# A change to a kernel

A Trainium2 kernel in raw Bass. Each change is traced through the code before it is run; then its result is given, and at the end why.

## The inputs

From the reference program:

~~~python
kernel_name = 'mk_gnn_ffn_d2_gnn_r8_2d706c'
~~~

The reference program's inputs, by name, type and shape:

~~~text
x: float32 [1536, 512]
src: int32 [49152]
dst: int32 [49152]
L0_gnn_img_feats: float32 [64, 36, 1024]
L0_gnn_Wf: float32 [512, 256]
L0_gnn_bf: float32 [256]
L0_gnn_Wi: float32 [1024, 256]
L0_gnn_bi: float32 [256]
L0_gnn_Wa: float32 [256, 1]
L0_gnn_ba: float32 [1]
L0_gnn_Wn: float32 [512, 512]
L0_gnn_bn: float32 [512]
L0_gnn_Wim: float32 [1024, 512]
L0_gnn_bim: float32 [512]
L0_gnn_Wap: float32 [1024, 512]
L0_gnn_bap: float32 [512]
L0_ffn_router_w: float32 [512, 8]
L0_ffn_w1: float32 [8, 512, 256]
L0_ffn_b1: float32 [8, 256]
L0_ffn_w2: float32 [8, 256, 512]
L0_ffn_b2: float32 [8, 512]
L0_ffn_gamma: float32 [8, 512]
L0_ffn_beta: float32 [8, 512]
L1_gnn_w_self: float32 [512, 512]
L1_gnn_w_neigh: float32 [512, 512]
L1_gnn_bias: float32 [512]
L1_gnn_gamma: float32 [512]
L1_gnn_beta: float32 [512]
~~~

## The kernel

This version passes the check below. Parts that the changes do not touch are left out, as marked.

~~~python
from contextlib import ExitStack
import concourse.bass as bass
from concourse import mybir
ALU = mybir.AluOpType
ACT = mybir.ActivationFunctionType
F32 = mybir.dt.float32
F32R = mybir.dt.float32r
BF16 = mybir.dt.bfloat16
I32 = mybir.dt.int32
U32 = mybir.dt.uint32
U16 = mybir.dt.uint16
I16 = mybir.dt.int16
AX_X = mybir.AxisListType.X
P = 128
RSQRT_MAGIC = 1597463007.0
TOPK = 2
EXACT = 4096
GNN_EPS = 1e-5
EXPERT_EPS = 1e-6
def gnn_moe_kernel(nc, x, src, dst, img, wf, bf, wi, bi, wa, ba, wn, bn, wim, bim, wap, bap,
                   router, w1, b1, w2, b2, ffn_gamma, ffn_beta,
                   w_self, w_neigh, l1_bias, l1_gamma, l1_beta, out, xf_dram, y_dram):
    N, D = x.shape
    NB = N // P
    DC = D // P
    NJ = N // 512
    JB = 512 // P
    EC = src.shape[1]
    KI, R = img.shape[1], img.shape[2]
    PJ = wf.shape[1]
    PC = PJ // P
    NE, F = w1.shape[0], w1.shape[2]
    FC = F // P
    NCH = (N * TOPK + NE * (P - 1)) // P
    SW = 32
    LOGIT_BANKS = (0, 1, 6)
    L1_BANKS = (0, 1, 7, 2, 3, 4, 5, 6)
    GC = 4
    EG = EC // GC
    WIN = 24
    XG = 3
    GB = NB // XG
    OB = 3
    L1_GROUPS = ((0, 3), (3, 6), (6, 9), (9, 11), (11, 12))
    assert 3 * EG == 8 * R and R % 3 == 0 and PC == 2 and NCH <= SW and D == 512 and N % 512 == 0 and NCH == 31
    with ExitStack() as ctx:
        def sb(name, shape, dt=F32):
            return ctx.enter_context(nc.sbuf_tensor(name, shape, dt))
        def sem(name):
            return ctx.enter_context(nc.semaphore(name))
        ps = ctx.enter_context(nc.psum_tensor("ps", [P, 8, 512], F32))
        AX = 0
        AW = AX + NB * D
        AH = AW + NE * DC * F
        AT = AH + NB * D
        AN = AT + NB * D
        def beneath(name, start, size):
            with ExitStack() as place:
                if start:
                    place.enter_context(nc.sbuf_tensor(name + "_before", [P, start], F32))
                return place.enter_context(nc.sbuf_tensor(name, [P, size], F32R))
# ... lines 62 to 65 left out
        def at(start, size):
            return arena[:, start:start + size]
        x_sb = at(AX, NB * D).rearrange("p (b d) -> p b d", b=NB)
        xn = at(AN, NB * D).rearrange("p (b d) -> p b d", b=NB)
        xT = at(AT, NB * D).rearrange("p (c n) -> p c n", c=DC)
        hT = at(AH, NB * D).rearrange("p (c n) -> p c n", c=DC)
        node_proj = at(AX, PC * N).rearrange("p (m n) -> p m n", m=PC)
# ... lines 73 to 76 left out
        wf_sb = at(AW, DC * PJ).rearrange("p (k n) -> p k n", k=DC)
# ... lines 78 to 88 left out
        xn3 = at(AW, NB * D).rearrange("p (b d) -> p b d", b=NB)
# ... lines 90 to 94 left out
        dst_f = work[:, 480:480 + EC]
# ... lines 96 to 103 left out
        OC = 2 * GC
        WW = NB * WIN
        def pair_rows(start, n):
            return at(start, n * OC // 2).bitcast(I16).rearrange("p (n c) -> p n c", c=OC)
# ... lines 108 to 145 left out
        ident = sb("ident", [P, P])
        ones_bf = sb("ones_bf", [P, P], BF16)
        before_bf = sb("before_bf", [P, P], BF16)
        row0 = sb("row0", [P, P])
        lo_16 = sb("lo_16", [P, EC], I16)
        win_16 = sb("win_16", [P, EC], I16)
        base_f = sb("base_f", [P, EG])
        base_i = sb("base_i", [P, EG], I32)
        outside = sb("outside", [P, 2])
        outside_bf = sb("outside_bf", [P, 1], BF16)
        loose = sb("loose", [P, 1], I32)
# ... lines 157 to 164 left out
        bfi = sb("bfi", [P, 2, PC])
        bfi_sum = sb("bfi_sum", [P, PC])
        wa_sb = sb("wa_sb", [P, PC])
        ba_sb = sb("ba_sb", [P, 1])
# ... lines 169 to 171 left out
        img_bias = sb("img_bias", [P, PC, R])
        img_ctx = work[:, 4608:4608 + D]
# ... lines 174 to 222 left out
        img_in = sem("img_in")
        attw_in = sem("attw_in")
# ... lines 225 to 231 left out
        consts_ready = sem("consts_ready")
# ... lines 233 to 238 left out
        edges_f = sem("edges_f")
        base_ps = sem("base_ps")
        outside_ready = sem("outside_ready")
        outside_ps = sem("outside_ps")
        loose_ready = sem("loose_ready")
# ... lines 244 to 249 left out
        scales_ready = sem("scales_ready")
        xn_ready = sem("xn_ready")
        tr_ps = sem("tr_ps")
        tr_sb = sem("tr_sb")
        img_ps = sem("img_ps")
        img_bias_ready = sem("img_bias_ready")
        img_ctx_ready = sem("img_ctx_ready")
        proj_ps = sem("proj_ps")
        proj_sb = sem("proj_sb")
# ... lines 259 to 281 left out
        lo_ready = sem("lo_ready")
# ... lines 283 to 328 left out
        TR_X, TR_H1, TR_ATT = 0, NB, 2 * NB
        TR_XF = TR_ATT + NJ
        TR_GATE = TR_XF + NB
        TR_X3 = TR_GATE + NJ
# ... lines 333 to 335 left out
        @block.sync
        def _(sp):
            sp.dma_start(src_i, src).then_inc(edges_in, 16)
            sp.dma_start(dst_i, dst).then_inc(edges_in, 16)
            for g in range(XG):
                sp.dma_start(x_sb[:, g * GB:(g + 1) * GB, :], xb_dram[:, g * GB:(g + 1) * GB, :]).then_inc(x_in[g], 16)
            sp.dma_start(img_sb[:], img).then_inc(img_in, 16)
            sp.dma_start(bfi[:, 0, :], bf).then_inc(img_in, 16)
            sp.dma_start(bfi[:, 1, :], bi).then_inc(img_in, 16)
            sp.dma_start(wi_sb, wi.rearrange("(k p) n -> p k n", p=P)).then_inc(img_in, 16)
            sp.dma_start(wim_sb, wim.rearrange("(k p) n -> p k n", p=P)).then_inc(img_in, 16)
            sp.dma_start(wf_sb, wf.rearrange("(k p) n -> p k n", p=P)).then_inc(attw_in, 16)
            sp.dma_start(wa_sb[:], wa).then_inc(attw_in, 16)
            sp.dma_start(ba_sb[:], ba.partition_broadcast(P)).then_inc(attw_in, 16)
            sp.dma_start(wn_sb, wn.rearrange("(k p) n -> p k n", p=P)).then_inc(gnnw_in, 16)
            sp.dma_start(wap_sb, wap.rearrange("(k p) n -> p k n", p=P)).then_inc(gnnw_in, 16)
            sp.dma_start(bn_sb[:], bn).then_inc(gnnw_in, 16)
            sp.dma_start(bim_sb[:], bim).then_inc(gnnw_in, 16)
            sp.dma_start(row_bias[:], bap.partition_broadcast(P)).then_inc(gnnw_in, 16)
            sp.dma_start(rw_sb[:], router.rearrange("(k p) n -> p k n", p=P)).then_inc(gnnw_in, 16)
            sp.dma_start(beta_sb[:], ffn_beta).then_inc(gnnw_in, 16)
            sp.wait_ge(agg_ps, DC * NJ)
            for g in range(XG):
                sp.dma_start(x_sb[:, g * GB:(g + 1) * GB, :], xb_dram[:, g * GB:(g + 1) * GB, :]).then_inc(
                    x_again[g], 16)
            sp.wait_ge(out_ps, NB)
            sp.dma_start(w1_sb.rearrange("p (e k f) -> p e k f", e=NE, k=DC),
                         w1.rearrange("e (k p) f -> p e k f", p=P)).then_inc(w1_in, 16)
            w2v = w2_sb.rearrange("p (e k d) -> p e k d", e=NE, k=FC)
            w2d = w2.rearrange("e (k p) d -> p e k d", p=P)
            sp.dma_start(w2v[:, 0:w2_cut], w2d[:, 0:w2_cut]).then_inc(w2_in, 16)
            sp.wait_ge(xn_ready, 2 * NB)
            sp.dma_start(xf_dram.rearrange("(b p) d -> p b d", p=P), xn).then_inc(xf_out, 16)
            sp.wait_ge(router_ps, 1)
            sp.dma_start(w2v[:, w2_cut:NE], w2d[:, w2_cut:NE]).then_inc(w2_in, 16)
            sp.dma_start(b1_row, b1.partition_broadcast(P)).then_inc(ffn_rows_in, 16)
            sp.wait_ge(xf_out, 16)
            sp.dma_start(b2_row, b2.partition_broadcast(P)).then_inc(ffn_rows_in, 16)
            sp.dma_start(gamma_row, ffn_gamma.partition_broadcast(P)).then_inc(ffn_rows_in, 16)
            def store(j, b):
                sp.wait_ge(yg_ready, j + 1)
                sp.dma_start(y_dram[bass.ds(j * P, P), :], yu[:, b, :]).then_inc(y_out[b], 16)
            with sp.Fori(0, NCH - 1, 2) as j:
                store(j, 0)
                store(j + 1, 1)
            store(NCH - 1, 0)
            sp.wait_ge(hid_ps, NCH)
            sp.dma_start(ws_sb, w_self.rearrange("(k p) n -> p k n", p=P)).then_inc(l1w_in, 16)
            sp.dma_start(row_bias[:], l1_bias.partition_broadcast(P)).then_inc(l1w_in, 16)
            sp.wait_ge(xs_ps, NCH)
            sp.wait_ge(xb_ready, NCH)
            sp.dma_start(l1g_row, l1_gamma.partition_broadcast(P)).then_inc(l1w_in, 16)
            sp.dma_start(l1b_row, l1_beta.partition_broadcast(P)).then_inc(l1w_in, 16)
            sp.wait_ge(agg_ps, 2 * DC * NJ)
            sp.dma_start(wg_sb, w_neigh.rearrange("(k p) n -> p k n", p=P)).then_inc(wg_in, 16)
            for b in range(NB):
                sp.wait_ge(fin_ready, b + 1)
                sp.dma_start(out_dram[:, b, :], x_sb[:, b, :]).then_inc(out_done, 16)
            sp.wait_ge(out_done, 16 * NB)
            for i in range(2):
                sp.wait_ge(y_out[i], 16 * ((NCH + 1 - i) // 2))
        @block.gpsimd
        def _(pool):
            pool.memset(ident[:], 0.0).then_inc(pool_order, 1)
            pool.memset(before_bf[:], 0.0).then_inc(pool_order, 1)
            pool.memset(row0[:], 0.0).then_inc(pool_order, 1)
            pool.wait_ge(pool_order, 3)
            pool.memset(row0[0:1, :], 1.0).then_inc(consts_ready, 1)
            pool.affine_select(out=ident[:], in_=ident[:], compare_op=ALU.not_equal, fill=1.0, base=0,
                               pattern=[[-1, P]], channel_multiplier=1).then_inc(consts_ready, 1)
            pool.affine_select(out=before_bf[:], in_=before_bf[:], compare_op=ALU.is_ge, fill=1.0, base=0,
                               pattern=[[-1, P]], channel_multiplier=1).then_inc(consts_ready, 1)
# ... lines 408 to 414 left out
            def sum_third(i):
                pool.wait_ge(scaled_sb, 3 * i + 3)
                pool.tensor_tensor(tanh_t[2][:, 1, :], tanh_t[2][:, 1, :], wa_sb[:, 1:2].to_broadcast([P, N]),
                                   ALU.mult).then_inc(third_scaled, 1)
                pool.wait_ge(third_scaled, i + 1)
                pool.tensor_tensor(tanh_t[2][:, 1, :], tanh_t[2][:, 1, :], tanh_t[2][:, 0, :],
                                   ALU.add).then_inc(third_ready, 1)
            with pool.Fori(0, R // 3) as i:
                sum_third(i)
            def gather(j):
                if j == 0:
                    pool.wait_ge(tok_ready, 2)
                    pool.wait_ge(xf_out, 16)
                    pool.wait_ge(beta_ps, NB)
                if j >= 2:
                    pool.wait_ge(xs_ps, j - 1)
                    pool.wait_ge(xb_ready, j - 1)
                pool.indirect_dma_start(out=xs[:, j % 2, :], out_offset=None, in_=xf_dram,
                                        in_offset=bass.IndirectOffsetOnAxis(tok[:, j:j + 1], 0)
                                        ).then_inc(xs_in[j % 2], 16)
            def scale(j):
                e = pool.value_load(chunk_e[0:1, j:j + 1], min_val=0, max_val=NE - 1)
                pool.wait_ge(yu_ready, j + 1)
                pool.tensor_tensor(yu[:, j % 2, :], yu[:, j % 2, :], gamma_row[:, bass.ds(e * D, D)],
                                   ALU.mult).then_inc(yg_ready, 1)
# ... lines 440 to 463 left out
            for b in range(NB):
                pool.wait_ge(hi_ready, b + 1)
                pool.wait_ge(tr_ps, TR_X3 + b + 1)
                pool.tensor_tensor(rows_lo[1][:, b, :], xn3[:, b, :], rows_hi[:, b, :].bitcast(F32),
                                   ALU.subtract).then_inc(lo_ready, 1)
            pool.wait_ge(l1w_in, 64)
            def add_beta(g0, g1):
                for b in range(g0, g1):
                    pool.wait_ge(gamma_done, b + 1)
                    pool.tensor_tensor(xn[:, b, :], xn[:, b, :], l1b_row, ALU.add).then_inc(beta_done, 1)
            def add_last(n):
                pool.wait_ge(alu_ready, n + 1)
                for b in range(*L1_GROUPS[n]):
                    pool.tensor_tensor(x_sb[:, b, :], x_sb[:, b, :], xn[:, b, :], ALU.add).then_inc(fin_ready, 1)
            for n, (g0, g1) in enumerate(L1_GROUPS):
                add_beta(g0, g1)
                if n > 0:
                    add_last(n - 1)
            add_last(len(L1_GROUPS) - 1)
        @block.tensor
        def _(pe):
            mm = nc.tensor.matmul
            pe.wait_ge(img_in, 80)
            for m in range(PC):
                for k in range(KI):
                    last = mm(ps[:, 0, m * R:(m + 1) * R], wi_sb[:, k, m * P:(m + 1) * P], img_sb[:, k, :],
                              start=(k == 0), stop=(k == KI - 1))
            last.then_inc(img_ps, 1)
            for k in range(KI):
                last = mm(ps[0:R, 1, :], img_sb[:, k, :], wim_sb[:, k, :], start=(k == 0), stop=(k == KI - 1))
            last.then_inc(img_ps, 1)
            def turn(t, pieces):
                if t >= 2:
                    pe.wait_ge(tr_sb, t - 1)
                if TR_H1 + 2 <= t < TR_ATT + 2:
                    pe.wait_ge(lo_ready, t - TR_H1 - 1)
                for to, fr in pieces:
                    last = nc.tensor.transpose(to, fr, ident[0:fr.shape[0], 0:fr.shape[0]])
                last.then_inc(tr_ps, 1)
            def turn_rows(t0, rows, ready, n0):
                for b in range(NB):
                    pe.wait_ge(ready, n0 + b + 1)
                    bank = ps[:, 6 + (t0 + b) % 2, :]
                    turn(t0 + b, [(bank[:, c * P:(c + 1) * P], rows[:, b, c * P:(c + 1) * P]) for c in range(DC)])
            pe.wait_ge(consts_ready, 9)
            turn_rows(TR_X, xn, xn_ready, 0)
            pe.wait_ge(edges_f, 1)
            pe.wait_ge(img_bias_ready, 1)
            mm(ps[:, 0, 0:EG], row0[:], dst_f[:, 0:EC:GC], start=True, stop=True).then_inc(base_ps, 1)
            pe.wait_ge(attw_in, 48)
            pe.wait_ge(tr_sb, TR_X + NB)
            for t in range(PC * NJ):
                m, j = t // NJ, t % NJ
                if t >= 4:
                    pe.wait_ge(proj_sb, t - 3)
                for k in range(DC):
                    last = mm(ps[:, 2 + t % 4, :], wf_sb[:, k, m * P:(m + 1) * P], xT[:, k, j * 512:(j + 1) * 512],
                              start=(k == 0), stop=(k == DC - 1))
                last.then_inc(proj_ps, 1)
            pe.wait_ge(outside_ready, 1)
            pe.wait_ge(img_ctx_ready, 1)
            mm(ps[:, 1, 0:1], ones_bf[:], outside_bf[:], start=True, stop=True).then_inc(outside_ps, 1)
            pe.wait_ge(loose_ready, 1)
            pe.wait_ge(proj_sb, PC * NJ)
            pe.wait_ge(logits_zero, 1)
            def logits_region(i, u):
                if u < 2:
                    pe.wait_ge(sum_ready, 2 * i + (u + 1))
                else:
                    pe.wait_ge(third_ready, i + 1)
                for j in range(NJ):
                    last = mm(ps[0:R, LOGIT_BANKS[j], :], region_col[:, u, :], tanh_t[u][:, 1, j * 512:(j + 1) * 512],
                              start=False, stop=True, skip_group_check=True)
                last.then_inc(att_ps, 1)
            def window_chunk(g, pair, q):
                if q % OC == 0:
                    pe.wait_ge(win_oh, pair + 1)
                if q % GC == 0:
                    pe.wait_ge(win_bank_free, g + 1)
                last = mm(ps[:, 2 + (q // GC) % 4, 0:WW], oh_lo[q // OC][:, :, q % OC],
                          oh_win[q // OC][:, :, q % OC], start=(q % GC == 0), stop=(q % GC == GC - 1))
                if q % GC == GC - 1:
                    last.then_inc(win_ps, 1)
# ... lines 547 to 551 left out
            def count_chunk(k, c, b, start, stop):
                pe.wait_ge(edge_oh, k * EC + c + 1)
                for s in range(2):
                    for j in range(NJ):
                        last = mm(ps[:, 2 + s * NJ + j, :], oh_src[:, b, s * P:(s + 1) * P],
                                  oh_dst[:, b, j * 512:(j + 1) * 512], start=start, stop=stop)
                last.then_inc(edge_oh_used, 1)
            pe.wait_ge(loose_ready, 1)
            n_loose = pe.value_load(loose[0:1, 0:1], min_val=0, max_val=P)
            with pe.If(n_loose > 0):
                pe.wait_ge(win_bank_free, EG + 4)
                pe.wait_ge(logits_sb, NJ)
                for k in range(NB // 2):
# ... lines 565 to 577 left out
            pe.wait_ge(gnnw_in, 112)
            pe.wait_ge(win_bank_free, EG + 4)
            for t in range(DC * NJ):
                j, m = t // DC, t % DC
# ... lines 582 to 599 left out
            def add_rest(layer, j):
                for s in range(NB):
                    n = (layer * NJ + j) * NB + s
                    pe.wait_ge(rest_ready, n + 1)
                    if layer == 0:
                        pe.wait_ge(lo_ready, s + 1)
                    else:
                        pe.wait_ge(lo_ready, NB + s + 1)
                        mm(ps[:, 6 + j % 2, :], ones_r, cf_rest[:, n % 2, :], start=False, stop=False)
                    for m in range(DC):
# ... lines 610 to 613 left out
            def aggregate(layer):
                for j in range(NJ):
                    if layer == 1:
                        if j < 2:
                            pe.wait_ge(tr_sb, TR_X3 + NB)
                        else:
                            pe.wait_ge(deg_read, j - 1)
                    for m in range(DC):
                        t = (layer * NJ + j) * DC + m
                        if t >= 6 and (layer == 0 or j * DC + m >= 6):
                            pe.wait_ge(agg_sb, t - 5)
                    for s in range(NB):
                        n = (layer * NJ + j) * NB + s
                        if s == NB - 1:
                            with pe.If(n_over > 0):
                                add_rest(layer, j)
                        pe.wait_ge(cf_ready, n + 1)
                        if j == 0:
                            pe.wait_ge(lo_ready, layer * NB + s + 1)
                        for m in range(DC):
                            bank = ps[:, (j * DC + m) % 6, :]
                            mm(bank, rows_hi[:, s, m * P:(m + 1) * P], cf[:, n % 3, :], start=(s == 0), stop=False)
                            last = mm(bank, rows_lo[layer][:, s, m * P:(m + 1) * P], cf[:, n % 3, :], start=False,
                                      stop=(layer == 1 and s == NB - 1))
                            if layer == 1 and s == NB - 1:
                                last.then_inc(agg_ps, 1)
                        if layer == 1:
                            last = mm(ps[:, 6 + j % 2, :], ones_r, cf[:, n % 3, :], start=(s == 0),
                                      stop=(s == NB - 1))
                        last.then_inc(cf_used, 1)
                    if layer == 0:
                        for m in range(DC):
                            mm(ps[:, (j * DC + m) % 6, :], img_ctx[0:R, m * P:(m + 1) * P],
                               attT[0:R, j * 512:(j + 1) * 512], start=False, stop=True).then_inc(agg_ps, 1)
            pe.wait_ge(tr_sb, TR_ATT + NJ)
            aggregate(0)
            def turn_group(g):
                for b in range(g * OB, (g + 1) * OB):
                    pe.wait_ge(xn_ready, NB + b + 1)
                    bank = ps[:, 6 + (TR_XF + b) % 2, :]
                    turn(TR_XF + b, [(bank[:, c * P:(c + 1) * P], xn[:, b, c * P:(c + 1) * P]) for c in range(DC)])
            def route_group(g):
                for b in range(g * OB, (g + 1) * OB):
                    pe.wait_ge(tr_sb, TR_XF + b + 1)
                    for k in range(DC):
                        last = mm(ps[:, 4, b * NE:(b + 1) * NE], xT[:, k, b * P:(b + 1) * P], rw_sb[:, k, :],
                                  start=(k == 0), stop=(k == DC - 1))
                return last
# ... lines 662 to 674 left out
            turn_group(NB // OB - 1)
            route_group(NB // OB - 1).then_inc(router_ps, 1)
            pe.wait_ge(sel_ready, 1)
            for s in range(NB):
# ... lines 679 to 689 left out
            for j in range(NJ):
                bank = ps[0:NE, 6 + (TR_GATE + j) % 2, :]
                turn(TR_GATE + j, [(bank[:, i * P:(i + 1) * P], gate_w[:, 0, j * JB + i, :]) for i in range(JB)])
            pe.wait_ge(tr_sb, TR_GATE + NJ)
            for b in range(NB):
                if b >= 2:
                    pe.wait_ge(beta_read, b - 1)
                mm(ps[:, 4 + b % 2, :], gate_T[0:NE, b * P:(b + 1) * P], beta_sb[:], start=True,
                   stop=True).then_inc(beta_ps, 1)
            pe.wait_ge(w1_in, 16)
            pe.wait_ge(w2_in, 32)
            pe.wait_ge(tok_ready, 2)
            pe.wait_ge(beta_read, NB)
            def turn_tokens(j, b, half, free):
                pe.wait_ge(xs_in[b], 16 * (half + 1))
                if free is not None:
                    pe.wait_ge(xs_T, free)
                for c in range(DC):
                    last = nc.tensor.transpose(ps[:, 4 + b, c * P:(c + 1) * P], xs[:, b, c * P:(c + 1) * P], ident[:])
                last.then_inc(xs_ps, 1)
            def expert_of(j):
                return pe.value_load(chunk_e[0:1, bass.ds(j, 1)], min_val=0, max_val=NE - 1)
            def hidden(j, b, free):
                e = expert_of(j)
                pe.wait_ge(xs_T, j + 1)
                if free is not None:
                    pe.wait_ge(hid_sb, free)
                for k in range(DC):
                    last = mm(ps[:, b, 0:F], xsT[:, b, k, :], w1_sb[:, bass.ds(e * (DC * F) + k * F, F)],
                              start=(k == 0), stop=(k == DC - 1))
                last.then_inc(hid_ps, 1)
            def turn_hidden(j, b, free):
                pe.wait_ge(hid_sb, j + 1)
                if free is not None:
                    pe.wait_ge(hidT_sb, free)
                for c in range(FC):
                    last = nc.tensor.transpose(ps[:, 6 + b, c * P:(c + 1) * P], hb[:, b, c * P:(c + 1) * P], ident[:])
                last.then_inc(hidT_ps, 1)
            def expert_out(j, b, free):
                e = expert_of(j)
                pe.wait_ge(hidT_sb, j + 1)
                if free is not None:
                    pe.wait_ge(yt_ready, free)
                for k in range(FC):
                    last = mm(ps[:, 2 + b, :], hbT[:, b, k, :], w2_sb[:, bass.ds(e * (FC * D) + k * D, D)],
                              start=(k == 0), stop=(k == FC - 1))
                last.then_inc(y_ps, 1)
            def expert_step(n, u, half, more=True):
                hidden(n + u, u % 2, n + (u - 1))
                if more:
                    turn_tokens(n + (u + 1), 1 - u % 2, half, n + u)
                expert_out(n + (u - 1), 1 - u % 2, n + (u - 2) if u > 1 else None)
                turn_hidden(n + u, u % 2, n + (u - 1))
# ... lines 743 to 748 left out
            with pe.Fori(0, (NCH - 5) // 2) as i:
                expert_step(2 * i, 3, i + 2)
                expert_step(2 * i, 4, i + 2)
            expert_step(NCH - 5, 3, NCH // 2)
            expert_step(NCH - 5, 4, 0, more=False)
            expert_out(NCH - 1, 0, NCH - 2)
            turn_rows(TR_X3, xn3, xn_ready, 2 * NB)
            pe.wait_ge(yt_ready, NCH)
            pe.wait_ge(ones_r_ready, 1)
            aggregate(1)
            pe.wait_ge(l1w_in, 64)
            def own(b):
                if b >= 8:
                    pe.wait_ge(l1_read, b - 7)
                elif L1_BANKS[b] in (6, 7):
                    pe.wait_ge(deg_read, NJ - L1_BANKS[b] % 2)
                elif b > 1:
                    pe.wait_ge(agg_sb, 2 * DC * NJ - 5 + L1_BANKS[b])
                for k in range(DC):
                    mm(ps[:, L1_BANKS[b % 8], :], xT[:, k, b * P:(b + 1) * P], ws_sb[:, k, :], start=(k == 0),
                       stop=False)
# ... lines 770 to 773 left out
            for b in range(NB):
                pe.wait_ge(mean_ready, DC * (b // JB + 1))
                for k in range(DC):
                    last = mm(ps[:, L1_BANKS[b % 8], :], hT[:, k, b * P:(b + 1) * P], wg_sb[:, k, :],
# ... lines 778 to 782 left out
        def _(act):
            def evac(to, fr):
                return nc.scalar.activation(to, fr, ACT.Copy)
            def apply_norm(to, fr, b):
                return nc.scalar.activation(to[:, b, :], fr[:, b, :], ACT.Identity, bias=shift[:, b:b + 1],
                                            scale=rstd[:, b:b + 1])
            def turned_out(t0, b, to):
                act.wait_ge(tr_ps, t0 + b + 1)
                evac(to, ps[:, 6 + (t0 + b) % 2, :].rearrange("p (c n) -> p c n", c=DC)).then_inc(tr_sb, 1)
            for g in range(XG):
                act.wait_ge(scales_ready, g + 1)
                for b in range(g * GB, (g + 1) * GB):
                    apply_norm(xn, x_sb, b).then_inc(xn_ready, 1)
                if g == 0:
                    act.wait_ge(img_ps, 2)
                    evac(img_ctx[0:R, :], ps[0:R, 1, :]).then_inc(img_ctx_ready, 1)
                for b in range(g * GB, (g + 1) * GB):
                    turned_out(TR_X, b, xT[:, :, b * P:(b + 1) * P])
            for t in range(PC * NJ):
                m, j = t // NJ, t % NJ
                act.wait_ge(proj_ps, t + 1)
                evac(node_proj[:, m, j * 512:(j + 1) * 512], ps[:, 2 + t % 4, :]).then_inc(proj_sb, 1)
            act.wait_ge(img_bias_ready, 1)
            act.wait_ge(proj_sb, PC * NJ)
            def tanh_region(r, u, before):
                def tanh(m):
                    return nc.scalar.activation(tanh_t[u][:, m, :], node_proj[:, m, :], ACT.Tanh,
                                                bias=img_bias[:, m, bass.ds(r, 1)])
                if before is not None:
                    if u < 2:
                        act.wait_ge(sum_ready, 2 * before + (u + 1))
                    else:
                        act.wait_ge(third_ready, before + 1)
                tanh(0).then_inc(tanh_sb, 1)
                act.wait_ge(tanh_sb, r + 1)
                nc.scalar.activation(tanh_t[u][:, 0, :], tanh_t[u][:, 0, :], ACT.Copy, scale=wa_sb[:, 0:1])
                if before is not None:
                    act.wait_ge(att_ps, 3 * before + (u + 1))
                tanh(1).then_inc(scaled_sb, 1)
# ... lines 822 to 827 left out
            for j in range(NJ):
                evac(logits_T[0:R, j * 512:(j + 1) * 512], ps[0:R, LOGIT_BANKS[j], :]).then_inc(logits_sb, 1)
            def h1_tile(t):
                j, m = t // DC, t % DC
                act.wait_ge(h1_ps, t + 1)
                nc.scalar.activation(hT[:, m, j * 512:(j + 1) * 512], ps[:, 2 + t % 4, :], ACT.Identity,
                                     bias=bn_sb[:, m:m + 1]).then_inc(h1_sb, 1)
# ... lines 835 to 843 left out
            for j in range(NJ):
                t = TR_ATT + j
                act.wait_ge(tr_ps, t + 1)
                evac(attT[0:R, j * 512:(j + 1) * 512], ps[0:R, 6 + t % 2, :]).then_inc(tr_sb, 1)
            for t in range(DC * NJ):
                j, m = t // DC, t % DC
# ... lines 850 to 852 left out
            for g in range(NB // OB):
                act.wait_ge(scales_ready, XG + g + 1)
                for b in range(g * OB, (g + 1) * OB):
                    apply_norm(xn, x_sb, b).then_inc(xn_ready, 1)
                for b in range(g * OB, (g + 1) * OB):
                    turned_out(TR_XF, b, xT[:, :, b * P:(b + 1) * P])
# ... lines 859 to 864 left out
            def tokens_out(j, b, free):
                act.wait_ge(xs_ps, j + 1)
                if free is not None:
                    act.wait_ge(hid_ps, free)
                evac(xsT[:, b], ps[:, 4 + b, :].rearrange("p (c n) -> p c n", c=DC)).then_inc(xs_T, 1)
            def hidden_out(j, b, free):
                act.wait_ge(hidT_ps, j + 1)
                if free is not None:
                    act.wait_ge(y_ps, free)
                nc.scalar.activation(hbT[:, b], ps[:, 6 + b, 0:F].rearrange("p (c n) -> p c n", c=FC),
                                     ACT.Relu).then_inc(hidT_sb, 1)
            def root(j, b):
                act.wait_ge(yv_ready, j + 1)
                nc.scalar.activation(e_mv[:, b, 3:4], e_mv[:, b, 2:3], ACT.Sqrt).then_inc(sd_ready, 1)
            def step(n, u, more=True):
                if more:
                    tokens_out(n + (u + 1), 1 - u % 2, n + u)
                hidden_out(n + u, u % 2, n + (u - 1))
                root(n + (u - 1), 1 - u % 2)
# ... lines 884 to 902 left out
            for t in range(DC * NJ):
                j, m = t // DC, t % DC
                act.wait_ge(agg_ps, DC * NJ + t + 1)
                evac(hT[:, m, j * 512:(j + 1) * 512], ps[:, (j * DC + m) % 6, :]).then_inc(agg_sb, 1)
            n0 = XG + 2 * NB // OB
            for n in range(len(L1_GROUPS) + 1):
                if n > 0:
                    g0, g1 = L1_GROUPS[n - 1]
                    act.wait_ge(scales_ready, n0 + 2 * n)
                    for b in range(g0, g1):
                        apply_norm(xn, x_sb, b).then_inc(xn_ready, 1)
                if n < len(L1_GROUPS):
                    g0, g1 = L1_GROUPS[n]
                    act.wait_ge(scales_ready, n0 + 2 * n + 1)
                    for b in range(g0, g1):
                        apply_norm(xn, xn, b).then_inc(hn_ready, 1)
        @block.vector
        def _(dve):
            order = [0]
            v = nc.vector
            def link(ins):
                order[0] += 1
                ins.then_inc(dve_order, 1)
                dve.wait_ge(dve_order, order[0])
            def rsqrt(to, var, tmp):
                link(v.tensor_scalar(tmp.bitcast(I32), var.bitcast(I32), 1, None, ALU.logical_shift_right))
                link(v.tensor_scalar(to.bitcast(I32), tmp.bitcast(I32), -1.0, RSQRT_MAGIC, ALU.mult, ALU.add))
                for _ in range(3):
                    link(v.tensor_tensor(tmp, to, to, ALU.mult))
                    link(v.scalar_tensor_tensor(out=tmp, in0=tmp, scalar=-0.5, in1=var, op0=ALU.mult, op1=ALU.mult))
                    link(v.scalar_tensor_tensor(out=to, in0=tmp, scalar=1.5, in1=to, op0=ALU.add, op1=ALU.mult))
            def row_scales(g0, g1):
                for b in range(g0, g1):
                    last = v.bn_aggr(mv[:, b, :], stats[:, b, :])
                link(last)
                link(v.tensor_scalar(var_e[:, g0:g1], mv[:, g0:g1, 1], GNN_EPS, None, ALU.add))
                rsqrt(rstd[:, g0:g1], var_e[:, g0:g1], nt_a[:, g0:g1])
                v.scalar_tensor_tensor(out=shift[:, g0:g1], in0=mv[:, g0:g1, 0], scalar=-1.0, in1=rstd[:, g0:g1],
                                       op0=ALU.mult, op1=ALU.mult).then_inc(scales_ready, 1)
            def row_norms(g0, g1):
                for b in range(g0, g1):
                    last = v.bn_stats(stats[:, b, :], x_sb[:, b, :])
                link(last)
                row_scales(g0, g1)
            dve.wait_ge(consts_ready, 9)
            v.tensor_copy(iota_f[:], iota_i[:])
            v.tensor_copy(first_key[:], key_i[:])
            v.memset(one_f[:], 1.0)
            v.memset(sel_bf[:], 0.0)
            for b in range(NB):
                v.memset(block_col[:, b:b + 1], float(b))
            link(v.tensor_copy(iota_p[:], iota_pi[:]))
            for g in range(XG):
                dve.wait_ge(x_in[g], 16)
                row_norms(g * GB, (g + 1) * GB)
            dve.wait_ge(img_in, 80)
            link(v.tensor_tensor(bfi_sum[:], bfi[:, 0, :], bfi[:, 1, :], ALU.add))
            dve.wait_ge(img_ps, 2)
            for m in range(PC):
                last = v.tensor_scalar(img_bias[:, m, :], ps[:, 0, m * R:(m + 1) * R], bfi_sum[:, m:m + 1], None,
                                       ALU.add)
            last.then_inc(img_bias_ready, 1)
            dve.wait_ge(edges_in, 32)
            v.tensor_copy(dst_f, dst_i).then_inc(edges_f, 1)
            v.tensor_scalar(edge_t.bitcast(I32), src_i, 7, None, ALU.logical_shift_right)
            link(v.tensor_scalar(edge_u.bitcast(I32), src_i, P - 1, None, ALU.bitwise_and))
            link(v.tensor_copy(lo_16[:], edge_u.bitcast(I32)))
            dve.wait_ge(base_ps, 1)
            link(v.tensor_scalar(base_f[:], ps[:, 0, 0:EG], float(N - WIN), None, ALU.min))
            v.tensor_copy(base_i[:], base_f[:])
            dve.wait_ge(edges_f, 1)
            link(v.tensor_tensor(edge_u.rearrange("p (g c) -> p g c", c=GC), dst_f.rearrange("p (g c) -> p g c", c=GC),
                                 base_f[:].unsqueeze(2).to_broadcast([P, EG, GC]), ALU.subtract))
            v.tensor_reduce(outside[:, 0:1], edge_u, AX_X, ALU.max)
            v.tensor_reduce(outside[:, 1:2], edge_u, AX_X, ALU.min)
            link(v.scalar_tensor_tensor(out=win_16[:], in0=edge_t.bitcast(I32), scalar=float(WIN), in1=edge_u,
                                        op0=ALU.mult, op1=ALU.add))
            link(v.tensor_scalar(outside[:, 0:1], outside[:, 0:1], WIN - 0.5, None, ALU.is_gt))
            link(v.tensor_scalar(outside[:, 1:2], outside[:, 1:2], 0.0, None, ALU.is_lt))
            v.tensor_tensor(outside_bf[:], outside[:, 0:1], outside[:, 1:2], ALU.max).then_inc(outside_ready, 1)
            dve.wait_ge(outside_ps, 1)
            v.tensor_copy(loose[:], ps[:, 1, 0:1]).then_inc(loose_ready, 1)
            def window_rows(pair, k):
                for to, num, of in ((oh_lo[k], num_win[:, 0:P, :], lo_16), (oh_win[k], num_win, win_16)):
                    last = v.tensor_tensor(to, num, of[:, bass.ds(OC * pair, OC)].unsqueeze(1).to_broadcast(
                        [P, num.shape[1], OC]), ALU.is_equal)
                last.then_inc(win_oh, 1)
            def window_add(g, u):
                base = dve.value_load(base_i[0:1, bass.ds(g, 1)], min_val=0, max_val=N - WIN)
                dve.wait_ge(win_ps, g + 1)
                dve.wait_ge(win_bank_free, g + 4)
                at_base = counts[:, :, bass.ds(base, WIN)]
                v.tensor_tensor(at_base, at_base, ps[:, 2 + u % 4, 0:WW].rearrange("p (b w) -> p b w", w=WIN),
                                ALU.add).then_inc(win_bank_free, 1)
            def mark_region(r, u):
                v.tensor_scalar(region_col[:, u, :], iota_f[:, 0:R], iota_f[:, bass.ds(r, 1)], None, ALU.is_equal)
            def sum_region(r, u):
                mark_region(r, u)
                dve.wait_ge(scaled_sb, r + 1)
                if u == 1:
                    mark_region(r + 1, 2)
                v.scalar_tensor_tensor(out=tanh_t[u][:, 1, :], in0=tanh_t[u][:, 1, :], scalar=wa_sb[:, 1:2],
                                       in1=tanh_t[u][:, 0, :], op0=ALU.mult, op1=ALU.add).then_inc(sum_ready, 1)
            dve.wait_ge(counts_zero, 1)
            dve.wait_ge(loose_ready, 1)
            dve.wait_ge(img_ctx_ready, 1)
            dve.wait_ge(proj_sb, PC * NJ)
            v.memset(nt_b[:, 0:1], 0.0).then_inc(win_bank_free, 4)
            for j in range(NJ):
                last = v.memset(ps[0:R, LOGIT_BANKS[j], :], 0.0)
            last.then_inc(logits_zero, 1)
            v.tensor_copy(num_win, iota_n[:, 0:WW].unsqueeze(2).to_broadcast([P, WW, OC])).then_inc(num_ready, 1)
            dve.wait_ge(num_ready, 1)
            window_rows(0, 0)
            sum_region(0, 0)
            sum_region(1, 1)
            window_rows(1, 1)
            def window_turn(i, more=True):
                for u in range(8):
                    if u % 2 == 0 and (more or u < 4):
                        window_rows(4 * i + (u // 2 + 2), (u // 2 + 2) % 4)
                    if u == 4 and more:
                        sum_region(3 * i + 3, 0)
                    if u == 7 and more:
                        sum_region(3 * i + 4, 1)
                    window_add(8 * i + u, u)
            with dve.Fori(0, R // 3 - 1) as i:
                window_turn(i)
            window_turn(R // 3 - 1, more=False)
            dve.wait_ge(win_bank_free, EG + 4)
            def edge_rows(k, c, b):
                v.tensor_scalar(oh_src[:, b, :], iota_n[:, 0:2 * P], src_k[:, bass.ds(c, 1)], None, ALU.is_equal)
                v.tensor_scalar(oh_dst[:, b, :], iota_n, dst_f[:, bass.ds(c, 1)], None,
                                ALU.is_equal).then_inc(edge_oh, 1)
            n_loose = dve.value_load(loose[0:1, 0:1], min_val=0, max_val=P)
            with dve.If(n_loose > 0):
                for k in range(NB // 2):
                    v.tensor_scalar(src_k, src_i, float(-2 * P * k), None, ALU.add).then_inc(src_k_ready, 1)
                    dve.wait_ge(src_k_ready, k + 1)
                    for c in range(2):
                        if k >= 1:
                            dve.wait_ge(edge_oh_used, k * EC + c - 1)
                        edge_rows(k, c, c)
                    with dve.Fori(0, EC // 2 - 1) as c:
                        for i in range(2):
                            dve.wait_ge(edge_oh_used, 2 * c + (k * EC + i + 1))
                            edge_rows(k, 2 * c + (i + 2), i)
                    dve.wait_ge(edge_oh_used, (k + 1) * EC)
                    for s in range(2):
                        last = v.tensor_copy(counts[:, 2 * k + s, :],
# ... lines 1053 to 1055 left out
            v.memset(nt_b[:, 0:1], 0.0).then_inc(counts_ready, 1)
            dve.wait_ge(attw_in, 48)
            dve.wait_ge(logits_turned, 1)
            link(v.tensor_scalar(att, ps[:, 0, 0:NB * R].rearrange("p (b r) -> p b r", b=NB), ba_sb[:, 0:1], None,
# ... lines 1060 to 1079 left out
            def rest_tiles(layer, j):
                for s in range(NB):
                    n = (layer * NJ + j) * NB + s
                    span = counts[:, s, j * 512:(j + 1) * 512]
                    if n >= 2:
                        dve.wait_ge(rest_used, n - 1)
                    v.tensor_copy(cf_rest[:, n % 2, :], span).then_inc(rest_rounded, 1)
                    dve.wait_ge(rest_rounded, n + 1)
                    v.tensor_tensor(cf_rest[:, n % 2, :], span, cf_rest[:, n % 2, :].bitcast(F32),
                                    ALU.subtract).then_inc(rest_ready, 1)
            def count_tiles(layer, j, s0, s1):
                for s in range(s0, s1):
                    n = (layer * NJ + j) * NB + s
                    if s == NB - 1:
                        with dve.If(n_over > 0):
                            rest_tiles(layer, j)
                    if n >= 3:
                        dve.wait_ge(cf_used, n - 2)
                    v.tensor_copy(cf[:, n % 3, :], counts[:, s, j * 512:(j + 1) * 512]).then_inc(cf_ready, 1)
# ... lines 1099 to 1176 left out
            def hidden_bias(j, b, free):
                e = dve.value_load(chunk_e[0:1, bass.ds(j, 1)], min_val=0, max_val=NE - 1)
                dve.wait_ge(hid_ps, j + 1)
                if free is not None:
                    dve.wait_ge(hidT_ps, free)
                v.tensor_tensor(hb[:, b, :], ps[:, b, 0:F], b1_row[:, bass.ds(e * F, F)], ALU.add).then_inc(hid_sb, 1)
            def residual(j, b):
                dve.wait_ge(y_ps, j + 1)
                dve.wait_ge(xb_ready, j + 1)
                v.tensor_tensor(yt[:, b, :], ps[:, 2 + b, :], xb[:, b, :], ALU.add).then_inc(yt_ready, 1)
                dve.wait_ge(yt_ready, j + 1)
                v.bn_stats(e_stats[:, b, :], yt[:, b, :]).then_inc(es_ready, 1)
                dve.wait_ge(es_ready, j + 1)
                v.memset(nt_b[:, 0:1], 0.0)
                v.bn_aggr(e_mv[:, b, 0:2], e_stats[:, b, :]).then_inc(em_ready, 1)
                dve.wait_ge(em_ready, j + 1)
                v.tensor_scalar(e_mv[:, b, 2:3], e_mv[:, b, 1:2], EXPERT_EPS, None, ALU.add).then_inc(yv_ready, 1)
# ... lines 1194 to 1240 left out
            def mean_span(j):
                dve.wait_ge(cf_used, (NJ + j + 1) * NB)
                link(v.tensor_scalar(deg_inv, ps[:, 6 + j % 2, :], 1.0, None, ALU.max))
                v.reciprocal(deg_inv, deg_inv).then_inc(deg_read, 1)
                dve.wait_ge(deg_read, j + 1)
                for m in range(DC):
                    dve.wait_ge(agg_sb, (NJ + j) * DC + m + 1)
                    part = hT[:, m, j * 512:(j + 1) * 512]
                    v.tensor_tensor(part, part, deg_inv, ALU.mult).then_inc(mean_ready, 1)
# ... lines 1250 to 1291 left out
            def alu_of(n):
                dve.wait_ge(xn_ready, 3 * NB + L1_GROUPS[n][1])
                alu_step(*L1_GROUPS[n])
# ... lines 1295 to 1315 left out
_OUTS = [((1536, 512), 'float32')]
def kernel(**inputs):
# ... lines 1318 to 1321 left out
    def cols(a):
        return np.asarray(a).reshape(-1, 128).T
# ... lines 1324 to 1342 left out
    for name, a in laid.items():
        a = np.ascontiguousarray(a)
        arrays[f"in_{name}_dram"] = a
        args.append(nc.dram_tensor(f"in_{name}_dram", a.shape, mb.dt.from_np(a.dtype), kind="ExternalInput").ap())
    for i, (shape, dtype) in enumerate(_OUTS):
        dt = mb.dt.from_np(np.dtype(dtype))
        args.append(nc.dram_tensor(f"out_{i}_dram", shape, dt, kind="ExternalOutput").ap())
    args.append(nc.dram_tensor("tokens_dram", (1536, 512), mb.dt.float32, kind="Internal").ap())
    args.append(nc.dram_tensor("expert_rows_dram", (31 * 128, 512), mb.dt.float32, kind="Internal").ap())
# ... lines 1352 to 1355 left out
~~~

## The check

Each version is built for the chip and then run in the instruction-level simulator with its race detector on. The run must end, and the outputs must be finite and agree with the reference within bounds. A version can fail by a data race, a semaphore race, a deadlock, NaN or inf, wrong values, a read of memory that it has not written, or a refusal by the build. The simulator fills memory that was never written with NaN and refuses most reads of bytes that still belong to an earlier tile.

## Change 1, to the kernel above

~~~diff
--- before.py
+++ after.py
@@ -339,14 +339,14 @@
             sp.dma_start(dst_i, dst).then_inc(edges_in, 16)
             for g in range(XG):
                 sp.dma_start(x_sb[:, g * GB:(g + 1) * GB, :], xb_dram[:, g * GB:(g + 1) * GB, :]).then_inc(x_in[g], 16)
+            sp.dma_start(wf_sb, wf.rearrange("(k p) n -> p k n", p=P)).then_inc(attw_in, 16)
+            sp.dma_start(wa_sb[:], wa).then_inc(attw_in, 16)
+            sp.dma_start(ba_sb[:], ba.partition_broadcast(P)).then_inc(attw_in, 16)
             sp.dma_start(img_sb[:], img).then_inc(img_in, 16)
             sp.dma_start(bfi[:, 0, :], bf).then_inc(img_in, 16)
             sp.dma_start(bfi[:, 1, :], bi).then_inc(img_in, 16)
             sp.dma_start(wi_sb, wi.rearrange("(k p) n -> p k n", p=P)).then_inc(img_in, 16)
             sp.dma_start(wim_sb, wim.rearrange("(k p) n -> p k n", p=P)).then_inc(img_in, 16)
-            sp.dma_start(wf_sb, wf.rearrange("(k p) n -> p k n", p=P)).then_inc(attw_in, 16)
-            sp.dma_start(wa_sb[:], wa).then_inc(attw_in, 16)
-            sp.dma_start(ba_sb[:], ba.partition_broadcast(P)).then_inc(attw_in, 16)
             sp.dma_start(wn_sb, wn.rearrange("(k p) n -> p k n", p=P)).then_inc(gnnw_in, 16)
             sp.dma_start(wap_sb, wap.rearrange("(k p) n -> p k n", p=P)).then_inc(gnnw_in, 16)
             sp.dma_start(bn_sb[:], bn).then_inc(gnnw_in, 16)
@@ -483,6 +483,34 @@
         @block.tensor
         def _(pe):
             mm = nc.tensor.matmul
+            def turn(t, pieces):
+                if t >= 2:
+                    pe.wait_ge(tr_sb, t - 1)
+                if TR_H1 + 2 <= t < TR_ATT + 2:
+                    pe.wait_ge(lo_ready, t - TR_H1 - 1)
+                for to, fr in pieces:
+                    last = nc.tensor.transpose(to, fr, ident[0:fr.shape[0], 0:fr.shape[0]])
+                last.then_inc(tr_ps, 1)
+            def turn_rows(t0, rows, n0, b0, b1):
+                for b in range(b0, b1):
+                    pe.wait_ge(xn_ready, n0 + b + 1)
+                    bank = ps[:, 6 + (t0 + b) % 2, :]
+                    turn(t0 + b, [(bank[:, c * P:(c + 1) * P], rows[:, b, c * P:(c + 1) * P]) for c in range(DC)])
+            pe.wait_ge(consts_ready, 9)
+            for j in range(NJ):
+                turn_rows(TR_X, xn, 0, j * JB, (j + 1) * JB)
+                pe.wait_ge(attw_in, 48)
+                pe.wait_ge(tr_sb, TR_X + (j + 1) * JB)
+                for m in range(PC):
+                    t = j * PC + m
+                    if t >= 4:
+                        pe.wait_ge(proj_sb, t - 3)
+                    for k in range(DC):
+                        last = mm(ps[:, 2 + t % 4, :], wf_sb[:, k, m * P:(m + 1) * P], xT[:, k, j * 512:(j + 1) * 512],
+                                  start=(k == 0), stop=(k == DC - 1))
+                    last.then_inc(proj_ps, 1)
+            pe.wait_ge(edges_f, 1)
+            mm(ps[:, 7, 0:EG], row0[:], dst_f[:, 0:EC:GC], start=True, stop=True).then_inc(base_ps, 1)
             pe.wait_ge(img_in, 80)
             for m in range(PC):
                 for k in range(KI):
@@ -492,37 +520,8 @@
             for k in range(KI):
                 last = mm(ps[0:R, 1, :], img_sb[:, k, :], wim_sb[:, k, :], start=(k == 0), stop=(k == KI - 1))
             last.then_inc(img_ps, 1)
-            def turn(t, pieces):
-                if t >= 2:
-                    pe.wait_ge(tr_sb, t - 1)
-                if TR_H1 + 2 <= t < TR_ATT + 2:
-                    pe.wait_ge(lo_ready, t - TR_H1 - 1)
-                for to, fr in pieces:
-                    last = nc.tensor.transpose(to, fr, ident[0:fr.shape[0], 0:fr.shape[0]])
-                last.then_inc(tr_ps, 1)
-            def turn_rows(t0, rows, ready, n0):
-                for b in range(NB):
-                    pe.wait_ge(ready, n0 + b + 1)
-                    bank = ps[:, 6 + (t0 + b) % 2, :]
-                    turn(t0 + b, [(bank[:, c * P:(c + 1) * P], rows[:, b, c * P:(c + 1) * P]) for c in range(DC)])
-            pe.wait_ge(consts_ready, 9)
-            turn_rows(TR_X, xn, xn_ready, 0)
-            pe.wait_ge(edges_f, 1)
-            pe.wait_ge(img_bias_ready, 1)
-            mm(ps[:, 0, 0:EG], row0[:], dst_f[:, 0:EC:GC], start=True, stop=True).then_inc(base_ps, 1)
-            pe.wait_ge(attw_in, 48)
-            pe.wait_ge(tr_sb, TR_X + NB)
-            for t in range(PC * NJ):
-                m, j = t // NJ, t % NJ
-                if t >= 4:
-                    pe.wait_ge(proj_sb, t - 3)
-                for k in range(DC):
-                    last = mm(ps[:, 2 + t % 4, :], wf_sb[:, k, m * P:(m + 1) * P], xT[:, k, j * 512:(j + 1) * 512],
-                              start=(k == 0), stop=(k == DC - 1))
-                last.then_inc(proj_ps, 1)
             pe.wait_ge(outside_ready, 1)
-            pe.wait_ge(img_ctx_ready, 1)
-            mm(ps[:, 1, 0:1], ones_bf[:], outside_bf[:], start=True, stop=True).then_inc(outside_ps, 1)
+            mm(ps[:, 7, EG:EG + 1], ones_bf[:], outside_bf[:], start=True, stop=True).then_inc(outside_ps, 1)
             pe.wait_ge(loose_ready, 1)
             pe.wait_ge(proj_sb, PC * NJ)
             pe.wait_ge(logits_zero, 1)
@@ -648,10 +647,7 @@
             pe.wait_ge(tr_sb, TR_ATT + NJ)
             aggregate(0)
             def turn_group(g):
-                for b in range(g * OB, (g + 1) * OB):
-                    pe.wait_ge(xn_ready, NB + b + 1)
-                    bank = ps[:, 6 + (TR_XF + b) % 2, :]
-                    turn(TR_XF + b, [(bank[:, c * P:(c + 1) * P], xn[:, b, c * P:(c + 1) * P]) for c in range(DC)])
+                turn_rows(TR_XF, xn, NB, g * OB, (g + 1) * OB)
             def route_group(g):
                 for b in range(g * OB, (g + 1) * OB):
                     pe.wait_ge(tr_sb, TR_XF + b + 1)
@@ -752,7 +748,7 @@
             expert_step(NCH - 5, 3, NCH // 2)
             expert_step(NCH - 5, 4, 0, more=False)
             expert_out(NCH - 1, 0, NCH - 2)
-            turn_rows(TR_X3, xn3, xn_ready, 2 * NB)
+            turn_rows(TR_X3, xn3, 2 * NB, 0, NB)
             pe.wait_ge(yt_ready, NCH)
             pe.wait_ge(ones_r_ready, 1)
             aggregate(1)
@@ -789,19 +785,22 @@
             def turned_out(t0, b, to):
                 act.wait_ge(tr_ps, t0 + b + 1)
                 evac(to, ps[:, 6 + (t0 + b) % 2, :].rearrange("p (c n) -> p c n", c=DC)).then_inc(tr_sb, 1)
-            for g in range(XG):
-                act.wait_ge(scales_ready, g + 1)
-                for b in range(g * GB, (g + 1) * GB):
+            def norm_span(j):
+                act.wait_ge(scales_ready, j + 1)
+                for b in range(j * JB, (j + 1) * JB):
                     apply_norm(xn, x_sb, b).then_inc(xn_ready, 1)
-                if g == 0:
-                    act.wait_ge(img_ps, 2)
-                    evac(img_ctx[0:R, :], ps[0:R, 1, :]).then_inc(img_ctx_ready, 1)
-                for b in range(g * GB, (g + 1) * GB):
+            norm_span(0)
+            for j in range(NJ):
+                for b in range(j * JB, (j + 1) * JB):
                     turned_out(TR_X, b, xT[:, :, b * P:(b + 1) * P])
-            for t in range(PC * NJ):
-                m, j = t // NJ, t % NJ
-                act.wait_ge(proj_ps, t + 1)
-                evac(node_proj[:, m, j * 512:(j + 1) * 512], ps[:, 2 + t % 4, :]).then_inc(proj_sb, 1)
+                if j + 1 < NJ:
+                    norm_span(j + 1)
+                for m in range(PC):
+                    t = j * PC + m
+                    act.wait_ge(proj_ps, t + 1)
+                    evac(node_proj[:, m, j * 512:(j + 1) * 512], ps[:, 2 + t % 4, :]).then_inc(proj_sb, 1)
+            act.wait_ge(img_ps, 2)
+            evac(img_ctx[0:R, :], ps[0:R, 1, :]).then_inc(img_ctx_ready, 1)
             act.wait_ge(img_bias_ready, 1)
             act.wait_ge(proj_sb, PC * NJ)
             def tanh_region(r, u, before):
@@ -955,20 +954,13 @@
             for g in range(XG):
                 dve.wait_ge(x_in[g], 16)
                 row_norms(g * GB, (g + 1) * GB)
-            dve.wait_ge(img_in, 80)
-            link(v.tensor_tensor(bfi_sum[:], bfi[:, 0, :], bfi[:, 1, :], ALU.add))
-            dve.wait_ge(img_ps, 2)
-            for m in range(PC):
-                last = v.tensor_scalar(img_bias[:, m, :], ps[:, 0, m * R:(m + 1) * R], bfi_sum[:, m:m + 1], None,
-                                       ALU.add)
-            last.then_inc(img_bias_ready, 1)
             dve.wait_ge(edges_in, 32)
             v.tensor_copy(dst_f, dst_i).then_inc(edges_f, 1)
             v.tensor_scalar(edge_t.bitcast(I32), src_i, 7, None, ALU.logical_shift_right)
             link(v.tensor_scalar(edge_u.bitcast(I32), src_i, P - 1, None, ALU.bitwise_and))
             link(v.tensor_copy(lo_16[:], edge_u.bitcast(I32)))
             dve.wait_ge(base_ps, 1)
-            link(v.tensor_scalar(base_f[:], ps[:, 0, 0:EG], float(N - WIN), None, ALU.min))
+            link(v.tensor_scalar(base_f[:], ps[:, 7, 0:EG], float(N - WIN), None, ALU.min))
             v.tensor_copy(base_i[:], base_f[:])
             dve.wait_ge(edges_f, 1)
             link(v.tensor_tensor(edge_u.rearrange("p (g c) -> p g c", c=GC), dst_f.rearrange("p (g c) -> p g c", c=GC),
@@ -981,7 +973,14 @@
             link(v.tensor_scalar(outside[:, 1:2], outside[:, 1:2], 0.0, None, ALU.is_lt))
             v.tensor_tensor(outside_bf[:], outside[:, 0:1], outside[:, 1:2], ALU.max).then_inc(outside_ready, 1)
             dve.wait_ge(outside_ps, 1)
-            v.tensor_copy(loose[:], ps[:, 1, 0:1]).then_inc(loose_ready, 1)
+            v.tensor_copy(loose[:], ps[:, 7, EG:EG + 1]).then_inc(loose_ready, 1)
+            dve.wait_ge(img_in, 80)
+            link(v.tensor_tensor(bfi_sum[:], bfi[:, 0, :], bfi[:, 1, :], ALU.add))
+            dve.wait_ge(img_ps, 2)
+            for m in range(PC):
+                last = v.tensor_scalar(img_bias[:, m, :], ps[:, 0, m * R:(m + 1) * R], bfi_sum[:, m:m + 1], None,
+                                       ALU.add)
+            last.then_inc(img_bias_ready, 1)
             def window_rows(pair, k):
                 for to, num, of in ((oh_lo[k], num_win[:, 0:P, :], lo_16), (oh_win[k], num_win, win_16)):
                     last = v.tensor_tensor(to, num, of[:, bass.ds(OC * pair, OC)].unsqueeze(1).to_broadcast(
~~~

### Trace

1. Hunks in order.
- Sync: the three `attw_in` loads (`wf_sb`, `wa_sb`, `ba_sb`) move ahead of the five `img_in` loads.
- Tensor: `turn_rows` takes a range `b0, b1`. Transposes and projections interleave per span j, with t = j·PC+m, bank 2+t%4. The base matmul moves to `ps[:, 7, 0:EG]`, and its `img_bias_ready` wait goes. The image matmuls follow it.
- Tensor: the outside matmul moves to `ps[:, 7, EG:EG + 1]`, and its `img_ctx_ready` wait goes.
- Tensor: `turn_group` and the `TR_X3` call use the new `turn_rows`.
- Scalar: the order becomes `norm_span(0)`, then per j `turned_out`, `norm_span(j + 1)`, and evacuations into `node_proj`. The `img_ctx` evacuation goes last.
- Vector: the `img_bias` block moves after `loose`; base and loose read bank 7.

2. Numbers. N=1536, D=512, NB=12, DC=4, NJ=3, JB=4, XG=3, GB=4, PC=2. GB equals JB, so `scales_ready` j+1 covers blocks 4j..4j+3, the blocks that `norm_span(j)` handles. The totals `attw_in` 48 and `img_in` 80 are unchanged, and both waits are for the full count.

3. Aliasing. `x_sb = at(AX, NB * D)` has shape [p, 12, 512], and block b covers floats 512b..512b+511. `node_proj = at(AX, PC * N)` has shape [p, 2, 1536] at the same start. Tile (m, j) covers floats 1536m+512j onward, which is x block 3m+j.
- j=0: t=0 gives block 0, t=1 gives block 3.
- j=1: t=2 gives block 1, t=3 gives block 4.
- j=2: t=4 gives block 2, t=5 gives block 5.

Before the change all twelve norms preceded every evacuation. Does an evacuation now overwrite an x block before it is read?

4. The DMA writes `x_sb` in this phase; its readers are `bn_stats` on Vector and `apply_norm` on Scalar.
- j=0 writes blocks 0 and 3. The `apply_norm` of block 3 raises `xn_ready` to 4. Tensor waits `xn_ready` ≥ 4 before transposing block 3, then waits `tr_sb` ≥ 4, then raises `proj_ps` to 1 and 2, which Scalar waits on. The reads of blocks 0 to 3 are complete by that chain. `bn_stats` of group 0 lies behind `scales_ready` 1.
- j=1 writes blocks 1 and 4. `proj_ps` 4 follows `turn_rows` of blocks 4..7, which waited `xn_ready` up to 8. `bn_stats` and the DMA of group 1 lie behind `scales_ready` 2, waited in `norm_span(1)`.
- j=2 writes blocks 2 and 5, behind `xn_ready` 12.

Blocks 8..11 are never covered by `node_proj`. No block is overwritten while unread.

5. `xT` and the projection. Span j reads `xT[:, k, j*512:(j+1)*512]`, written by `turned_out` for blocks 4j..4j+3. `pe.wait_ge(tr_sb, TR_X + (j + 1) * JB)` gives 4, 8, 12. Banks for t=0..5 are 2, 3, 4, 5, 2, 3. t=4 waits `proj_sb` ≥ 1 (t=0, bank 2) and t=5 waits ≥ 2 (t=1, bank 3). Scalar numbers t the same way, so tile and bank match.

6. Transpose banks 6 and 7. `turn(t)` waits `tr_sb` ≥ t−1, which is the evacuation of t−2 in the same bank. Across spans t=4 waits 3, already met. `wf_sb` is read only after `attw_in` 48.

7. Is there a cycle of waits?
- Scalar: norm 0..3, turned_out 0..3, `norm_span(1)` (needs `scales_ready` 2 from Vector, which needs from other queues only `x_in[0]`, `x_in[1]` and `consts_ready`), evac t=0,1, turned_out 4..7, and so on.
- Tensor at j=1 needs `xn_ready` 5..8, raised in `norm_span(1)` before Scalar waits `proj_ps` 1. At j=2 it needs `xn_ready` 12 from `norm_span(2)`, which follows turned_out 7, and `proj_sb` 1 and 2, raised earlier.
- After the loop Tensor waits `edges_f` 1, raised by Vector after its norms and `edges_in` 32. It raises `base_ps`, waits `img_in`, raises `img_ps` to 2, then waits `outside_ready`. Vector raises that after `base_ps`.
- Vector then waits `outside_ps`, raises `loose_ready`, waits `img_ps` 2 (already met), and raises `img_bias_ready`. Scalar raises `img_ctx_ready` after `img_ps` 2.

Every wait has a producer that does not depend on it.

8. Bank 7, base matmul. The last earlier use is the transpose t=11 (6+11%2 = 7), read by Scalar, which raises `tr_sb` to 12. Tensor waited `tr_sb` ≥ 12 at j=2, before the base matmul. That wait orders the write after the read.

9. Bank 7, outside matmul. `start=True` clears the written-bits of the bank. The Trainium skill, "PSUM — Partial Sum Buffer", states that only bits are cleared, not data, and that two engines on one bank and quadrant collide even at different addresses. Vector reads `ps[:, 7, 0:EG]` inside `link`, which waits for completion on `dve_order`. `outside_ready` is raised later, and Tensor waits on it before writing column EG. Both matmuls are single with start and stop, so nothing accumulates. Vector reads column EG after `outside_ps` 1. The offset is fp32-aligned. EG+1 ≤ 512 depends on R, with EG = 8R/3; `WW`-style use of `ps[0:R, ...]` bounds R ≤ 128, so EG ≤ 341.

10. Next writer of bank 7. Tensor waits `loose_ready` 1, raised by the copy out of bank 7, before anything later. `LOGIT_BANKS` is (0, 1, 6), so bank 7 is not zeroed there. The `TR_H1` transposes come later on Tensor, behind that wait.

11. Removed waits. `img_bias_ready` on Tensor protected bank 0 from the base matmul, which has left bank 0. `img_ctx_ready` protected bank 1 from the outside matmul, which has left bank 1. The next writer of both is the Vector memset of `LOGIT_BANKS`.
- Bank 1: `dve.wait_ge(img_ctx_ready, 1)` remains.
- Bank 6: the last Scalar read is t=10, behind `tr_sb` 12, `proj_ps` and `proj_sb` 6.
- Bank 0: Vector reads it for `img_bias`, then memsets `ps[0:R, 0, :]`. Vector itself never waits `img_bias_ready`.

12. Is that read ordered before that memset? In the old code several `link` waits on later Vector instructions, and the chain `img_bias_ready`, Tensor, `base_ps`, lay between them. In the new code the waits between are `counts_zero`, `loose_ready`, `img_ctx_ready` and `proj_sb` 6.
- `loose_ready` comes from an instruction issued before the `img_bias` reads.
- `img_ctx_ready` and `proj_sb` are raised by Scalar before its `act.wait_ge(img_bias_ready, 1)`.
- The producer of `counts_zero` is left out.

No printed semaphore ties the completion of the reads of `ps[:, 0, m*R:(m+1)*R]` to the memset of `ps[0:R, 0, :]`. The bytes overlap on partitions 0..R−1, columns 0..2R−1. Only queue order on Vector separates them, with the `nt_b` memset between. The Trainium skill, "VectorE: DVE Perf Modes", measures a hazard for same-engine read-after-write and notes that one intervening op removes it. This pair is write-after-read; on that case the Trainium skill does not say. The PSUM page states that the Vector queue is strict FIFO. An in-order datapath reads for the earlier instruction before an instruction two places later writes.

13. The logits matmuls into bank 0 wait `logits_zero`, raised by the last memset. Their inputs also pass through Scalar's tanh, which waits `img_bias_ready`, so Tensor's writes follow the `img_bias` read by semaphore. `bfi_sum` is read after its `link`.

14. `turn_group` waits `xn_ready` NB+b+1 and `TR_X3` waits 2·NB+b+1, the same values as before.

15. Weighing. The alias of `node_proj` over `x_sb` closes through `xn_ready`, `tr_sb` and `proj_ps`. Bank 7 closes through `tr_sb` 12, `outside_ready` and `loose_ready`. No cycle appears. The riskiest access is the memset of bank 0 after the moved `img_bias` read. It rests on FIFO order on one engine, with `v.memset(nt_b[:, 0:1], 0.0)` between, and a race report there is possible. The forecast is a pass, with a data race as the alternative.

Verdict before the run: it passes the check (chance of passing: 62 in 100).

### Result

The version failed with a data race.

~~~text
RaceCondition: Single-core race (core 0)
WRITE(ps) without proper synchronization with prior op READ(ps) which is DVE instruction #96, but this WRITE is only synchronized with DVE instructions through #95.
Prior Instruction I-5650 : DVE TensorScalarPtr wait:S[img_ps]>=2 out=[dt.float32@img_bias_set:[[72, 128], [1, 36]]] in=[dt.float32@ps_set:[[4096, 128], [1, 36]], dt.float32@bfi_sum_set:[[2, 128], [1, 1]]] op0=AluOpType.add reverse0=False op1=AluOpType.bypass reverse1=False apply_transpose=False is_tensor_scalar_addr=False is_scalar_tensor_tensor=False is_tensor_tensor_scan=False negate_second_output=False 
Current Instruction I-5657 : DVE Memset out=[dt.float32@ps_set:[[4096, 36], [1, 512]]] mode=Const constant=0 
~~~

## Trying a fix

Step 12 found this fault. The READ, #96, is an `img_bias` read of `ps[:, 0, m * R:(m + 1) * R]` with R=36; the WRITE, I-5657, is a `LOGIT_BANKS` memset, ordered only through #95. A Vector wait on `img_bias_ready` must separate them; queue order does not suffice.

~~~diff
--- before.py
+++ after.py
@@ -1007,4 +1007,5 @@
             dve.wait_ge(img_ctx_ready, 1)
             dve.wait_ge(proj_sb, PC * NJ)
+            dve.wait_ge(img_bias_ready, 1)
             v.memset(nt_b[:, 0:1], 0.0).then_inc(win_bank_free, 4)
             for j in range(NJ):
~~~

The second `img_bias` read raises `img_bias_ready`, so Vector clears bank 0 only after both in-order reads complete. The producer precedes the wait on the same queue and needs only `img_in` and `img_ps`, so no cycle arises, and the count stays 1. Banks 1 and 6 keep their waits. The remaining risk is a later alias through left-out views that the first fault hid. Chance of passing: 88 in 100.

The patched version passed the check.

The run confirms that one Vector wait on `img_bias_ready` before the memsets closes the reported race and that no second fault lay behind it in the check; the patched version was not run on a chip. It cures the fault and keeps the whole change. The "must" of the try is too strict: before the change, waits on later Vector instructions kept the pair ordered without a Vector wait on `img_bias_ready`. The wait also holds back the `nt_b` memset that raises `win_bank_free`, which the reported pair does not need; a wait directly before the `LOGIT_BANKS` loop would order that pair too.

## Why change 1 failed

The rule comes from the message: between two Vector compute instructions such as these, a write must be synchronized with the earlier read of the same bytes, even on one engine. Before the change, later `link` waits and the chain `img_bias_ready`, base matmul, `base_ps` lay between the reads and the memsets. Harm on a chip is unsettled, not run: the measurement that step 12 cites does not settle this pair.

The trace in hindsight. Steps 11 and 12 found the pair: "No printed semaphore ties the completion of the reads of `ps[:, 0, m*R:(m+1)*R]` to the memset". Step 12 then closed it with "An in-order datapath reads for the earlier instruction before an instruction two places later writes." That was assumed without support: strict FIFO gives issue order, and the measurement that the step cited is for read-after-write. Step 15 carried the assumption into a pass.

The printed code showed the gap, apart from `counts_zero`, whose producer is left out: no `link` lies between the moved reads and the memsets, and in the failing version Vector does not wait for `img_bias_ready` between them. An unordered overlap should have ranked as a race.

Corrections: the "two places later" of step 12 holds only for the m=1 read; the memset lies three instructions after the m=0 read, since the m=1 read and the `nt_b` memset are between. Step 9 cited `WW` wrongly for the bound on R; R=36 gives EG=96.

To carry over. When a block that reads a PSUM bank is moved later on its engine, check whether an explicit drain, or a semaphore wait on the completion of the read or of a later compute instruction in that queue, still lies between the read and the next write to those bytes on the same engine. Queue order plus an intervening instruction did not satisfy the race detector here.
